# A change to a kernel

A Trainium2 kernel in raw Bass. Each change is traced through the code before it is run; then its result is given, and at the end why.

## The inputs

From the reference program:

~~~python
kernel_name = 'mk_dlrm_tower_d1_rec_r8_f29b60'
~~~

The reference program's inputs, by name, type and shape:

~~~text
r_dense_features: float32 [2048, 128]
ids: int32 [2048, 26]
tbl_0: float32 [1000, 128]
tbl_1: float32 [125000, 128]
tbl_2: float32 [12500, 128]
tbl_3: float32 [1250, 128]
tbl_4: float32 [12500, 128]
tbl_5: float32 [1000, 128]
tbl_6: float32 [1250, 128]
tbl_7: float32 [1000, 128]
tbl_8: float32 [1000, 128]
tbl_9: float32 [1000, 128]
tbl_10: float32 [12500, 128]
tbl_11: float32 [1000, 128]
tbl_12: float32 [1250, 128]
tbl_13: float32 [1250, 128]
tbl_14: float32 [1250, 128]
tbl_15: float32 [1000, 128]
tbl_16: float32 [1000, 128]
tbl_17: float32 [12500, 128]
tbl_18: float32 [1250, 128]
tbl_19: float32 [1250, 128]
tbl_20: float32 [1000, 128]
tbl_21: float32 [1000, 128]
tbl_22: float32 [1250, 128]
tbl_23: float32 [1000, 128]
tbl_24: float32 [1250, 128]
tbl_25: float32 [12500, 128]
W_top1: float32 [607, 512]
b_top1: float32 [512]
W_top2: float32 [512, 256]
b_top2: float32 [256]
W_top3: float32 [256, 1]
~~~

## The kernel

This version passes the check below.

~~~python
from contextlib import ExitStack
import numpy as np
import concourse.bass as bass
from concourse import mybir
F32 = mybir.dt.float32
F32R = mybir.dt.float32r
F16 = mybir.dt.float16
I32 = mybir.dt.int32
ALU = mybir.AluOpType
ACT = mybir.ActivationFunctionType
P = 128
TABLES = 26
N = TABLES + 1
B = 2048
HOT_ROWS = 1000
HOT = 9
ROWS = [1000, 125000, 12500, 1250, 12500, 1000, 1250, 1000, 1000, 1000, 12500, 1000, 1250, 1250, 1250, 1000, 1000,
        12500, 1250, 1250, 1000, 1000, 1250, 1000, 1250, 12500]
HOT_TABLES = [f for f in range(TABLES) if ROWS[f] == HOT_ROWS][:HOT]
GATHERED_TABLES = [f for f in range(TABLES) if f not in HOT_TABLES]
GATHERED = len(GATHERED_TABLES)
FEATURES = [0] + [1 + f for f in GATHERED_TABLES + HOT_TABLES]
HOT_FEATURE = 1 + GATHERED
HOT_P = 125
HOT_STEPS = HOT_ROWS // HOT_P
HOT_CUT = 112
TILE_COUNT = B // P
GROUP = 256
GROUPS = B // GROUP
TILES = GROUP // P
EMBED_SLOTS = 2 * TILES
SLOT_PLACES = N // HOT_STEPS
RAW_PLACES = TILES * SLOT_PLACES + 1
RING = 2
PAIR = 2
PAIR_ROWS = HOT * GROUPS // PAIR
HALF = N // 2
UNITS = HALF + 1
CHUNKS = 3
UNIT_P = UNITS * N // CHUNKS
H1, H2 = 512, 256
H1_CHUNKS, H2_CHUNKS = H1 // P, H2 // P
BLOCK = 4
TILE_BLOCKS = P // BLOCK
GROUP_BLOCKS = GROUP // BLOCK
ROUND_BLOCKS = 16
TILE_ROUNDS = TILE_BLOCKS // ROUND_BLOCKS
ROUNDS = TILES * TILE_ROUNDS
PER_BANK = 4
TILE_BANKS = -(-GATHERED // PER_BANK)
TRANSPOSE_USES = TILES * TILE_BANKS
EVEN_BANKS, ODD_BANKS = -(-TILE_BANKS // 2), TILE_BANKS // 2
SCRATCH = 4096
FIRST_IDS = 2 * TILES
MLP_USES = H1_CHUNKS + H2_CHUNKS + 1
STEPS = [
    "G0 Q0 H0 Q1 S0 M0 H1 G1 H2 W0 M1 Q2 W1 M2 H3 W2 Q3 Q4 W3 M3 D0".split(),
    "G0 Q0 H4 W4 M4 E0 Q1 H5 W5 G1 H6 Q2 M5 Q3 Q4 H7 H8 M6".split(),
]
LAST_STEPS = [
    "G0 Q0 S0 M0 Q1 G1 M1 M2 Q2 M3 D0 M4 Q3 M5 M6 Q4".split(),
    "G0 G1".split(),
]
FIRST_STEPS = "H0 Q0 H1 Q1 H2 H3 Q2 H4 H5 Q3 H6 H7 Q4 E0 H8".split()
def dlrm_tower(nc, dense_t, ids, hot_ids, row_numbers, tables, w1_dense, w1_again, w1_units, b1, w2, b2, w3, identity, late_rows, bounce, y):
    ctx = ExitStack()
    with ctx:
        def sb(name, shape, dtype):
            return ctx.enter_context(nc.sbuf_tensor(name, shape, dtype))
        def ps(name, shape):
            return ctx.enter_context(nc.psum_tensor(name, shape, F32))
        def sem(name):
            return ctx.enter_context(nc.semaphore(name))
        identity_sb = sb("identity_sb", [P, P], F32)
        late_sb = sb("late_sb", [P, HALF], I32)
        w1d_hi = sb("w1d_hi", [P, H1], F32R)
        w1d_lo = sb("w1d_lo", [P, H1], F32R)
        w1u_hi = sb("w1u_hi", [UNIT_P, CHUNKS, H1], F32R)
        w1u_lo = sb("w1u_lo", [UNIT_P, CHUNKS, H1], F32R)
        w2_hi = sb("w2_hi", [P, H1_CHUNKS, H2], F32R)
        w2_lo = sb("w2_lo", [P, H1_CHUNKS, H2], F32R)
        w3_sb = sb("w3_sb", [P, H2_CHUNKS], F32)
        b1_sb = sb("b1_sb", [P, H1_CHUNKS], F32)
        b2_sb = sb("b2_sb", [P, H2_CHUNKS], F32)
        ids_sb = sb("ids_sb", [P, TILE_COUNT, TABLES], I32)
        rows = sb("rows", [P, TILES, GATHERED, P], F32)
        dense_sb = sb("dense_sb", [P, 2, GROUP], F32)
        hot_ids_sb = sb("hot_ids_sb", [PAIR_ROWS, PAIR * GROUP], F16)
        selector = sb("selector", [PAIR_ROWS, PAIR_ROWS], F16)
        row_numbers_sb = sb("row_numbers_sb", [HOT_P, HOT_STEPS], F32)
        table_hi = sb("table_hi", [HOT_P, HOT, HOT_STEPS, P], F32R)
        table_lo = sb("table_lo", [HOT_P, HOT, HOT_STEPS, P], F32R)
        one_hot = sb("one_hot", [HOT_P, RING, HOT_STEPS, GROUP], F32R)
        embed_t = sb("embed_t", [P, EMBED_SLOTS, P, N], F32)
        units = sb("units", [P, 2, UNITS, GROUP_BLOCKS], F32)
        packed_hi = sb("packed_hi", [UNIT_P, BLOCK, CHUNKS, GROUP_BLOCKS], F32R)
        packed_lo = sb("packed_lo", [UNIT_P, BLOCK, CHUNKS, GROUP_BLOCKS], F32R)
        dense_hi = sb("dense_hi", [P, BLOCK, GROUP_BLOCKS], F32R)
        dense_lo = sb("dense_lo", [P, BLOCK, GROUP_BLOCKS], F32R)
        hidden1_hi = sb("hidden1_hi", [P, H1_CHUNKS, GROUP], F32R)
        hidden1_lo = sb("hidden1_lo", [P, H1_CHUNKS, GROUP], F32R)
        scratch = sb("scratch", [P, 4, GROUP], F32)
        hidden2_first = sb("hidden2_first", [P, GROUP], F32)
        y_sb = sb("y_sb", [P, TILE_COUNT], F32)
        def by_chunk(at):
            return at.rearrange("p (s c q) -> p s c q", s=BLOCK, c=CHUNKS)
        packed_raw = by_chunk(scratch[0:UNIT_P, 0:CHUNKS, :].rearrange("p c b -> p (c b)"))
        hidden1_raw = scratch[:, 0:2, :]
        last_packed_raw = by_chunk(rows[0:UNIT_P, 0, 0:2 * CHUNKS, :].rearrange("p c d -> p (c d)"))
        y_rows = scratch[0:TILE_COUNT, 0, 0:P]
        hidden2 = [hidden2_first[:, :], scratch[:, CHUNKS, :]]
        spare = [embed_t[0:HOT_P, slot].rearrange("p b f -> p (b f)") for slot in range(TILES, EMBED_SLOTS)]
        places = [x[:, at * HOT_STEPS * P:(at + 1) * HOT_STEPS * P] for x in spare for at in range(SLOT_PLACES)]
        places.append(scratch[0:HOT_P, :, :].rearrange("p c b -> p (c b)"))
        raw_tables = [places[k % RAW_PLACES].rearrange("p (j d) -> p j d", d=P) for k in range(HOT)]
        landing = [scratch[:, 0:2, :].rearrange("p c b -> p (c b)"), scratch[:, 2:4, :].rearrange("p c b -> p (c b)"),
                   units[:, 1].rearrange("p k q -> p (k q)")[:, 0:H1]]
        w1d_sb, w1a_sb = landing[0], landing[1]
        transpose_ps = ps("transpose_ps", [P, 2, PER_BANK, P])
        gram_ps = ps("gram_ps", [P, 2, 512])
        hot_ids_ps = ps("hot_ids_ps", [P, 512])
        hot_ps = ps("hot_ps", [P, 512])
        mlp_ps = ps("mlp_ps", [P, 2, 512])
        weights_loaded = sem("weights_loaded")
        pieces_loaded = sem("pieces_loaded")
        const_loaded = sem("const_loaded")
        late_loaded = sem("late_loaded")
        ids_loaded = [sem("first_ids_loaded"), sem("other_ids_loaded")]
        gathered = [[sem(f"gathered{i}_{u}") for u in range(TILE_BANKS)] for i in range(TILES)]
        dense_loaded = sem("dense_loaded")
        dense_placed = sem("dense_placed")
        raw_loaded = [sem(f"raw_loaded{k}") for k in range(HOT)]
        hi_split = sem("hi_split")
        lo_split = sem("lo_split")
        hot_ids_loaded = sem("hot_ids_loaded")
        selector_ready = sem("selector_ready")
        hot_ids_ready = sem("hot_ids_ready")
        one_hot_ready = sem("one_hot_ready")
        hot_ready = sem("hot_ready")
        hot_copied = sem("hot_copied")
        banks_zeroed = sem("banks_zeroed")
        weights_hi = sem("weights_hi")
        weights_lo = sem("weights_lo")
        w1_summed = sem("w1_summed")
        transposed = sem("transposed")
        even_copied = sem("even_copied")
        odd_copied = sem("odd_copied")
        gram_ready = sem("gram_ready")
        late_copied = sem("late_copied")
        early_copied = sem("early_copied")
        units_stored = sem("units_stored")
        units_packed = sem("units_packed")
        dense_split_hi = sem("dense_split_hi")
        dense_split_lo = sem("dense_split_lo")
        units_hi = sem("units_hi")
        units_lo = sem("units_lo")
        hidden1_split = sem("hidden1_split")
        mlp_ready = sem("mlp_ready")
        mlp_copied = sem("mlp_copied")
        y_stored = sem("y_stored")
        pieces = [(landing[c][0:UNIT_P], w1u_hi[:, c, :], w1u_lo[:, c, :]) for c in range(CHUNKS)]
        pieces.append((scratch[:, :, :], w2_hi[:, :, :], w2_lo[:, :, :]))
        pieces.append((w1d_sb, w1d_hi[:, :], w1d_lo[:, :]))
        def features(u):
            return range(1 + u * GATHERED // TILE_BANKS, 1 + (u + 1) * GATHERED // TILE_BANKS)
        def embed_slot(g, t2):
            return (TILES * g + t2) % EMBED_SLOTS
        def over_group(g, f):
            first = embed_slot(g, 0)
            return embed_t[:, first:first + TILES, :, f]
        def dense_group(g):
            return dense_sb[:, g % 2, :]
        def dense_columns(g):
            return dense_group(g).rearrange("p (q s) -> p s q", s=BLOCK)
        def gram_slot(i, first, last):
            return gram_ps[:, i % 2, 0:ROUND_BLOCKS * N].rearrange("p (q m) -> p q m", m=N)[:, :, first:last]
        def hot_bank(n):
            return hot_ps[:, 0:GROUP] if n % 2 == 0 else mlp_ps[:, 1, 0:GROUP]
        def bank_copies(tile, u):
            return tile * (EVEN_BANKS if u % 2 == 0 else ODD_BANKS) + u // 2 + 1
        def embed_source(t2, u):
            return transpose_ps[:, (t2 * TILE_BANKS + u) % 2, 0:len(features(u)), :]
        def embed_target(g, t2, u):
            f = features(u)
            return embed_t[:, embed_slot(g, t2), :, f[0]:f[-1] + 1].rearrange("p b n -> p n b")
        def unit_slot(buf, r, first, last):
            return units[:, buf, first:last, r * ROUND_BLOCKS:(r + 1) * ROUND_BLOCKS].rearrange("p k q -> p q k")
        block = ctx.enter_context(nc.Block())
        @block.sync
        def _(sp):
            def load_ids(part, tiles):
                sp.dma_start(ids_sb[:, tiles, :], ids[:, tiles, :]).then_inc(ids_loaded[part], 16)
            def load_dense(g):
                if g >= 2:
                    sp.wait_ge(dense_placed, g - 1)
                    sp.wait_ge(dense_split_lo, g - 1)
                sp.dma_start(dense_group(g), dense_t[:, g * GROUP:(g + 1) * GROUP]).then_inc(dense_loaded, 16)
            def load_hot_table(k):
                if k >= RAW_PLACES:
                    sp.wait_ge(lo_split, k - RAW_PLACES + 1)
                for p in (slice(0, HOT_CUT), slice(HOT_CUT, HOT_P)):
                    sp.dma_start(raw_tables[k][p],
                                 tables[HOT_TABLES[k]].rearrange("(p j) d -> p j d", p=HOT_P)[p]).then_inc(raw_loaded[k], 16)
            def pack(g, buf, landing):
                sp.wait_ge(early_copied, ROUNDS * (g + 1))
                sp.dma_start(bounce, units[:, buf].rearrange("p k q -> p (k q)")).then_inc(units_stored, 16)
                sp.wait_ge(units_stored, 16 * (g + 1))
                by_row = bounce.rearrange("(s n) x -> s (n x)", s=BLOCK)[:, 0:N * UNITS * GROUP_BLOCKS]
                sp.dma_start(landing.rearrange("p s c q -> p s (c q)"),
                             by_row.rearrange("s (p x) -> p s x", p=UNIT_P)).then_inc(units_packed, 16)
            load_ids(0, slice(0, FIRST_IDS))
            sp.dma_start(identity_sb[:, :], identity).then_inc(const_loaded, 16)
            sp.dma_start(row_numbers_sb[:, :], row_numbers).then_inc(const_loaded, 16)
            load_hot_table(0)
            load_hot_table(1)
            load_ids(1, slice(FIRST_IDS, TILE_COUNT))
            load_dense(0)
            sp.dma_start(late_sb[:, :], late_rows).then_inc(late_loaded, 16)
            for k in range(2, min(HOT, RAW_PLACES)):
                load_hot_table(k)
            sp.dma_start(b1_sb[:, :], b1).then_inc(weights_loaded, 16)
            sp.dma_start(b2_sb[:, :], b2).then_inc(weights_loaded, 16)
            sp.dma_start(w3_sb[:, :], w3).then_inc(weights_loaded, 16)
            for k in range(RAW_PLACES, HOT):
                load_hot_table(k)
            load_dense(1)
            sp.wait_ge(lo_split, HOT)
            for c in range(CHUNKS):
                sp.dma_start(pieces[c][0], w1_units.rearrange("(p c) h -> c p h", c=CHUNKS)[c]).then_inc(pieces_loaded, 16)
            sp.wait_ge(weights_lo, CHUNKS)
            sp.dma_start(scratch[:, :, :], w2.rearrange("(c p) h -> p c h", p=P)).then_inc(weights_loaded, 16)
            sp.wait_ge(weights_lo, CHUNKS + 1)
            sp.dma_start(w1d_sb, w1_dense).then_inc(weights_loaded, 16)
            sp.dma_start(w1a_sb, w1_again).then_inc(weights_loaded, 16)
            sp.wait_ge(weights_lo, len(pieces))
            for g in range(GROUPS - 1):
                if g + 2 < GROUPS:
                    load_dense(g + 2)
                pack(g, g % 2, packed_raw)
            sp.wait_ge(units_packed, 16 * (GROUPS - 1))
            pack(GROUPS - 1, 1, last_packed_raw)
            sp.wait_ge(mlp_copied, MLP_USES * GROUPS + 2)
            sp.dma_start(y.rearrange("(t p) c -> t (p c)", p=P), y_rows).then_inc(y_stored, 16)
            sp.wait_ge(y_stored, 16)
        @block.gpsimd
        def _(pool):
            def gather(tile):
                t2 = tile % TILES
                if tile == 0:
                    pool.wait_ge(ids_loaded[0], 16)
                elif tile == FIRST_IDS:
                    pool.wait_ge(ids_loaded[1], 16)
                for u in range(TILE_BANKS):
                    if tile >= TILES:
                        pool.wait_ge(transposed, TILE_BANKS * (tile - TILES) + u + 1)
                    for f in features(u):
                        table = GATHERED_TABLES[f - 1]
                        nc.gpsimd.indirect_dma_start(
                            rows[:, t2, f - 1, :], None, tables[table],
                            bass.IndirectOffsetOnAxis(ids_sb[:, tile, table:table + 1], 0)).then_inc(gathered[t2][u], 16)
            nc.gpsimd.dma_start(hot_ids_sb[:, :], hot_ids).then_inc(hot_ids_loaded, 16)
            for tile in range(TILE_COUNT):
                gather(tile)
        def next_tile(g, buf, t2):
            return (g, buf, 1) if t2 == 0 else (g + 1, 1 - buf, 0)
        @block.scalar
        def _(act):
            def embed_copy(g, buf, t2, u):
                act.wait_ge(transposed, TRANSPOSE_USES * g + t2 * TILE_BANKS + u + 1)
                nc.scalar.copy(embed_target(g, t2, u), embed_source(t2, u)).then_inc(even_copied, 1)
            def mlp_copy(g, buf, m):
                act.wait_ge(mlp_ready, MLP_USES * g + m + 1)
                src = mlp_ps[:, m % 2, 0:GROUP]
                if m < H1_CHUNKS:
                    if m >= 2:
                        act.wait_ge(hidden1_split, H1_CHUNKS * g + m - 1)
                    nc.scalar.activation(hidden1_raw[:, m % 2, :], src, ACT.Relu, bias=b1_sb[:, m:m + 1])
                    nc.scalar.activation(hidden1_hi[:, m, :], src, ACT.Relu, bias=b1_sb[:, m:m + 1]).then_inc(mlp_copied, 1)
                elif m < H1_CHUNKS + H2_CHUNKS:
                    c = m - H1_CHUNKS
                    nc.scalar.activation(hidden2[c].rearrange("p (q s) -> p s q", s=BLOCK),
                                         src.rearrange("p (s q) -> p s q", s=BLOCK),
                                         ACT.Relu, bias=b2_sb[:, c:c + 1]).then_inc(mlp_copied, 1)
                else:
                    nc.scalar.copy(y_sb[:, bass.ds(g * TILES, TILES)], src[:, 0:TILES]).then_inc(mlp_copied, 1)
            def dense_place(g):
                act.wait_ge(dense_loaded, 16 * (g + 1))
                if g >= 2:
                    act.wait_ge(gram_ready, ROUNDS * (g - 1))
                nc.scalar.copy(over_group(g, 0), dense_group(g).rearrange("p (t b) -> p t b", t=TILES)).then_inc(dense_placed, 1)
            def dense_upper(g):
                if g >= 1:
                    act.wait_ge(mlp_ready, MLP_USES * (g - 1) + H1_CHUNKS)
                nc.scalar.copy(dense_hi[:, :, :], dense_columns(g)).then_inc(dense_split_hi, 1)
            def units_upper(g, landing=packed_raw):
                act.wait_ge(units_packed, 16 * (g + 1))
                nc.scalar.copy(packed_hi[:, :, :, :], landing).then_inc(units_hi, 1)
            def late_columns(g, buf, r):
                act.wait_ge(gram_ready, ROUNDS * g + r + 1)
                nc.scalar.copy(unit_slot(buf, r, 0, UNITS), gram_slot(r, HALF, N)).then_inc(late_copied, 1)
            def hot_copy(g, k, buf):
                act.wait_ge(hot_ready, HOT * g + k + 1)
                out = over_group(g, HOT_FEATURE + k)
                nc.scalar.copy(out, hot_bank(k).rearrange("p (t b) -> p t b", t=TILES)).then_inc(hot_copied, 1)
            def group(g, buf, steps, mlp_before=True):
                for t2 in range(TILES):
                    for step, n in [(x[0], int(x[1:])) for x in steps[t2]]:
                        if step == "G":
                            late_columns(g, buf, t2 * TILE_ROUNDS + n)
                        elif step == "Q" and n % 2 == 0:
                            embed_copy(*next_tile(g, buf, t2), n)
                        elif step == "H":
                            hot_copy(g + 1, n, 1 - buf)
                        elif step == "E":
                            dense_place(g + 1)
                        elif step == "D":
                            dense_upper(g)
                        elif step == "S" and mlp_before:
                            units_upper(g - 1)
                        elif step == "M" and mlp_before:
                            mlp_copy(g - 1, 1 - buf, n)
                        elif step == "W" and not mlp_before and n < len(pieces):
                            weights_upper(n)
            act.sem_inc(mlp_copied, 1)
            def split_hi(k):
                act.wait_ge(raw_loaded[k], 16 * 2)
                nc.scalar.copy(table_hi[:, k], raw_tables[k]).then_inc(hi_split, 1)
            def weights_upper(n):
                if n < CHUNKS:
                    act.wait_ge(pieces_loaded, 16 * CHUNKS)
                elif n == CHUNKS:
                    act.wait_ge(weights_loaded, 16 * 4)
                else:
                    act.wait_ge(w1_summed, 1)
                loaded, hi, _ = pieces[n]
                nc.scalar.copy(hi, loaded).then_inc(weights_hi, 1)
            split_hi(0)
            for step, n in [(x[0], int(x[1:])) for x in FIRST_STEPS]:
                if step == "H":
                    if n + 1 < HOT:
                        split_hi(n + 1)
                    hot_copy(0, n, 0)
                elif step == "E":
                    dense_place(0)
                elif n % 2 == 0:
                    embed_copy(0, 0, 0, n)
            group(0, 0, STEPS, False)
            for i in range(GROUPS // 2 - 1):
                group(2 * i + 1, 1, STEPS)
                group(2 * i + 2, 0, STEPS)
            group(GROUPS - 1, 1, LAST_STEPS)
            units_upper(GROUPS - 1, last_packed_raw)
            for m in range(MLP_USES):
                mlp_copy(GROUPS - 1, 1, m)
            act.wait_ge(mlp_ready, MLP_USES * GROUPS + 1)
            nc.scalar.copy(y_rows, mlp_ps[0:TILE_COUNT, 1, 0:P]).then_inc(mlp_copied, 1)
        @block.vector
        def _(dve):
            def early_columns(g, buf, r):
                dve.wait_ge(late_copied, ROUNDS * g + r + 1)
                rows_taken = late_sb[:, None, :].to_broadcast([P, ROUND_BLOCKS, HALF])
                nc.vector.copy_predicated(unit_slot(buf, r, 1, UNITS), rows_taken, gram_slot(r, 0, HALF)).then_inc(
                    early_copied, 1)
            def make_one_hot(k):
                if k >= RING:
                    dve.wait_ge(hot_ready, k - RING + 1)
                if k % PAIR == 0:
                    dve.wait_ge(hot_ids_ready, k // PAIR + 1)
                ids = hot_ids_ps[0:HOT_P, None, k % PAIR * GROUP:(k % PAIR + 1) * GROUP]
                nc.vector.tensor_tensor(one_hot[:, k % RING], ids.to_broadcast([HOT_P, HOT_STEPS, GROUP]),
                                        row_numbers_sb[:, :, None].to_broadcast([HOT_P, HOT_STEPS, GROUP]),
                                        ALU.is_equal).then_inc(one_hot_ready, 1)
            def embed_copy(g, buf, t2, u):
                dve.wait_ge(transposed, TRANSPOSE_USES * g + t2 * TILE_BANKS + u + 1)
                nc.vector.tensor_copy(embed_target(g, t2, u), embed_source(t2, u)).then_inc(odd_copied, 1)
            def lower(whole, hi, lo):
                return nc.vector.tensor_tensor(lo, whole, hi.bitcast(F32), ALU.subtract)
            def split_lo(k):
                dve.wait_ge(hi_split, k + 1)
                lower(raw_tables[k], table_hi[:, k], table_lo[:, k]).then_inc(lo_split, 1)
            def dense_lower(g):
                dve.wait_ge(dense_split_hi, g + 1)
                lower(dense_columns(g), dense_hi[:, :, :], dense_lo[:, :, :]).then_inc(dense_split_lo, 1)
            def units_lower(g, landing=packed_raw):
                dve.wait_ge(units_hi, g + 1)
                lower(landing, packed_hi[:, :, :, :], packed_lo[:, :, :, :]).then_inc(units_lo, 1)
            def hidden1_lower(g, m):
                dve.wait_ge(mlp_copied, MLP_USES * g + m + 2)
                lower(hidden1_raw[:, m % 2, :], hidden1_hi[:, m, :], hidden1_lo[:, m, :]).then_inc(hidden1_split, 1)
            def group(g, buf, steps, mlp_before=True):
                for t2 in range(TILES):
                    for step, n in [(x[0], int(x[1:])) for x in steps[t2]]:
                        if step == "G":
                            early_columns(g, buf, t2 * TILE_ROUNDS + n)
                        elif step == "Q" and n % 2 == 1:
                            embed_copy(*next_tile(g, buf, t2), n)
                        elif step == "H" and HOT * (g + 1) + n + RING < GROUPS * HOT:
                            make_one_hot(HOT * (g + 1) + n + RING)
                        elif step == "D":
                            dense_lower(g)
                        elif step == "S" and mlp_before:
                            units_lower(g - 1)
                        elif step == "M" and mlp_before and n < H1_CHUNKS:
                            hidden1_lower(g - 1, n)
                        elif step == "W" and not mlp_before and n <= CHUNKS:
                            dve.wait_ge(weights_hi, n + 1)
                            lower(*pieces[n]).then_inc(weights_lo, 1)
                        elif step == "W" and not mlp_before and n == len(pieces):
                            dve.wait_ge(weights_hi, n)
                            lower(*pieces[n - 1]).then_inc(weights_lo, 1)
                        elif step == "W" and not mlp_before:
                            dve.wait_ge(weights_loaded, 16 * 6)
                            nc.vector.tensor_tensor(w1d_sb, w1d_sb, w1a_sb, ALU.add).then_inc(w1_summed, 1)
            nc.vector.memset(gram_ps[:, :, :], 0.0).then_inc(banks_zeroed, 1)
            dve.wait_ge(const_loaded, 16 * 2)
            nc.vector.tensor_copy(selector[:, :], identity_sb[0:PAIR_ROWS, 0:PAIR_ROWS]).then_inc(selector_ready, 1)
            make_one_hot(0)
            split_lo(0)
            make_one_hot(1)
            for step, n in [(x[0], int(x[1:])) for x in FIRST_STEPS]:
                if step == "H":
                    if n + 1 < HOT:
                        split_lo(n + 1)
                    make_one_hot(n + RING)
                elif step == "Q" and n % 2 == 1:
                    embed_copy(0, 0, 0, n)
            dve.wait_ge(late_loaded, 16)
            group(0, 0, STEPS, False)
            for i in range(GROUPS // 2 - 1):
                group(2 * i + 1, 1, STEPS)
                group(2 * i + 2, 0, STEPS)
            group(GROUPS - 1, 1, LAST_STEPS)
            units_lower(GROUPS - 1, last_packed_raw)
            for m in range(H1_CHUNKS):
                hidden1_lower(GROUPS - 1, m)
        @block.tensor
        def _(pe):
            odd_bank = {"tables": 0, "stages": 0}
            ids_bank = {"next": None}
            def transposes(g, buf, t2, u):
                tile = TILES * g + t2
                pe.wait_ge(gathered[t2][u], 16 * len(features(u)) * (g + 1))
                if u >= 2:
                    pe.wait_ge(even_copied if u % 2 == 0 else odd_copied, bank_copies(tile, u - 2))
                elif tile >= 1:
                    last = u + TILE_BANKS - 2
                    pe.wait_ge(even_copied if last % 2 == 0 else odd_copied, bank_copies(tile - 1, last))
                for i, f in enumerate(features(u)):
                    last = nc.tensor.transpose(transpose_ps[:, (t2 * TILE_BANKS + u) % 2, i, :], rows[:, t2, f - 1, :], identity_sb[:, :])
                last.then_inc(transposed, 1)
            def broadcast_ids(pair):
                if pair >= 1:
                    pe.wait_ge(one_hot_ready, PAIR * pair)
                ids_bank["next"] = None
                nc.tensor.matmul(hot_ids_ps[0:HOT_P, :],
                                 selector[:, pair:pair + 1].to_broadcast([PAIR_ROWS, HOT_P]), hot_ids_sb[:, :],
                                 start=True, stop=True).then_inc(hot_ids_ready, 1)
            def look_up(g, n):
                k = g * HOT + n
                spread_next_ids()
                pe.wait_ge(one_hot_ready, k + 1)
                if g == 0:
                    pe.wait_ge(lo_split, n + 1)
                if n == 0 and k >= 1:
                    pe.wait_ge(hot_copied, k)
                elif k >= 2:
                    pe.wait_ge(hot_copied, k - 1)
                if n % 2 == 1 and odd_bank["stages"]:
                    pe.wait_ge(mlp_copied, odd_bank["stages"])
                for step in range(HOT_STEPS):
                    for table in (table_hi, table_lo):
                        last = nc.tensor.matmul(hot_bank(n), table[:, n, step, :], one_hot[:, k % RING, step, :],
                                                start=(step == 0 and table is table_hi),
                                                stop=(step == HOT_STEPS - 1 and table is table_lo))
                last.then_inc(hot_ready, 1)
                if n % 2 == 1:
                    odd_bank["tables"] = k + 1
                if k % PAIR == 0 and k + PAIR < GROUPS * HOT:
                    ids_bank["next"] = k // PAIR + 1
            def spread_next_ids():
                if ids_bank["next"] is not None:
                    broadcast_ids(ids_bank["next"])
            def gram(g, buf, t2, n, first):
                r = t2 * TILE_ROUNDS + n
                if n == 0:
                    pe.wait_ge(even_copied, bank_copies(TILES * g + t2, TILE_BANKS - 1))
                    pe.wait_ge(odd_copied, bank_copies(TILES * g + t2, TILE_BANKS - 2))
                    pe.wait_ge(hot_copied, HOT * (g + 1))
                    pe.wait_ge(dense_placed, g + 1)
                if not (first and r < 2):
                    pe.wait_ge(early_copied, ROUNDS * g + r - 1)
                slot = embed_slot(g, t2)
                for q in range(ROUND_BLOCKS):
                    for s in range(BLOCK):
                        b = (n * ROUND_BLOCKS + q) * BLOCK + s
                        last = nc.tensor.matmul(gram_ps[32 * s:32 * s + N, r % 2, q * N:(q + 1) * N],
                                                embed_t[:, slot, b, :], embed_t[:, slot, b, :], start=True, stop=True)
                last.then_inc(gram_ready, 1)
            def three_products(out, w, x, start, stop):
                nc.tensor.matmul(out, w[0], x[0], start=start, stop=False)
                nc.tensor.matmul(out, w[0], x[1], start=False, stop=False)
                return nc.tensor.matmul(out, w[1], x[0], start=False, stop=stop)
            def mlp(g, buf, m):
                out = mlp_ps[:, m % 2, 0:GROUP]
                need = H1_CHUNKS + H2_CHUNKS if m == H1_CHUNKS + H2_CHUNKS else max(m - 1, 0)
                pe.wait_ge(mlp_copied, MLP_USES * g + need + 1)
                if m % 2 == 1:
                    pe.wait_ge(hot_copied, odd_bank["tables"])
                    odd_bank["stages"] = MLP_USES * g + m + 2
                if m < H1_CHUNKS:
                    h = slice(m * P, (m + 1) * P)
                    if m == 0:
                        pe.wait_ge(dense_split_lo, g + 1)
                    three_products(out, (w1d_hi[:, h], w1d_lo[:, h]), (dense_hi[:, :, :], dense_lo[:, :, :]), True, False)
                    if m == 0:
                        pe.wait_ge(units_lo, g + 1)
                    for c in range(CHUNKS):
                        last = three_products(out, (w1u_hi[:, c, h], w1u_lo[:, c, h]),
                                              (packed_hi[:, :, c, :], packed_lo[:, :, c, :]), False, c == CHUNKS - 1)
                elif m < H1_CHUNKS + H2_CHUNKS:
                    h = slice((m - H1_CHUNKS) * P, (m - H1_CHUNKS + 1) * P)
                    for c in range(H1_CHUNKS):
                        if m == H1_CHUNKS:
                            pe.wait_ge(hidden1_split, H1_CHUNKS * g + c + 1)
                        last = three_products(out, (w2_hi[:, c, h], w2_lo[:, c, h]),
                                              (hidden1_hi[:, c, :], hidden1_lo[:, c, :]), c == 0, c == H1_CHUNKS - 1)
                else:
                    for t in range(TILES):
                        for c in range(H2_CHUNKS):
                            last = nc.tensor.matmul(out[:, t:t + 1], hidden2[c][:, t * P:(t + 1) * P], w3_sb[:, c:c + 1],
                                                    start=(c == 0), stop=(c == H2_CHUNKS - 1))
                last.then_inc(mlp_ready, 1)
            def group(g, buf, steps, first=False):
                for t2 in range(TILES):
                    for step, n in [(x[0], int(x[1:])) for x in steps[t2]]:
                        if step == "G":
                            gram(g, buf, t2, n, first)
                        elif step == "Q":
                            transposes(*next_tile(g, buf, t2), n)
                        elif step == "H":
                            look_up(g + 1, n)
                        elif step == "M" and not first:
                            mlp(g - 1, 1 - buf, n)
                        if step in "GQM":
                            spread_next_ids()
            pe.wait_ge(const_loaded, 16 * 2)
            pe.wait_ge(selector_ready, 1)
            pe.wait_ge(hot_ids_loaded, 16)
            broadcast_ids(0)
            for step, n in [(x[0], int(x[1:])) for x in FIRST_STEPS]:
                if step == "H":
                    look_up(0, n)
                elif step == "Q":
                    transposes(0, 0, 0, n)
                    spread_next_ids()
            pe.wait_ge(banks_zeroed, 1)
            group(0, 0, STEPS, first=True)
            pe.wait_ge(weights_loaded, 16 * 6)
            pe.wait_ge(weights_lo, len(pieces))
            for i in range(GROUPS // 2 - 1):
                group(2 * i + 1, 1, STEPS)
                group(2 * i + 2, 0, STEPS)
            group(GROUPS - 1, 1, LAST_STEPS)
            for m in range(MLP_USES):
                mlp(GROUPS - 1, 1, m)
            pe.wait_ge(mlp_copied, MLP_USES * GROUPS + 1)
            nc.tensor.transpose(mlp_ps[0:TILE_COUNT, 1, 0:P], y_sb[:, :], identity_sb[:, :]).then_inc(mlp_ready, 1)
def unit_rows():
    def pair(i, j):
        i, j = min(i, j), max(i, j)
        return P + i * N - i * (i + 1) // 2 + (j - i - 1)
    seen, rows = set(), -np.ones((N, UNITS), int)
    for k in range(UNITS):
        for n in range(N):
            m = k - 1 if k and k <= n < k + HALF else HALF + k
            row = pair(FEATURES[n], FEATURES[m]) if n != m else -1
            if row not in seen | {-1}:
                seen.add(row)
                rows[n, k] = row
    assert len(seen) == N * (N - 1) // 2
    return rows.reshape(-1)
def by_partition(x):
    return np.ascontiguousarray(x.reshape(-1, P).T)
def kernel(**inputs):
    import concourse.bacc as bacc
    from concourse.bass_utils import run_bass_kernel_spmd
    a = {name: np.asarray(x) for name, x in inputs.items()}
    pairs = P + N * (N - 1) // 2
    w1 = a["W_top1"]
    where = unit_rows()
    w1_units = np.zeros((UNITS * N, H1), w1.dtype)
    w1_units[where >= 0] = w1[where[where >= 0]]
    late = np.zeros((BLOCK, 32, HALF), np.int32)
    for k in range(1, UNITS):
        late[:, k:k + HALF, k - 1] = 1
    given = {
        "dense_t": np.ascontiguousarray(a["r_dense_features"].T),
        "ids": np.ascontiguousarray(a["ids"].reshape(TILE_COUNT, P, TABLES).transpose(1, 0, 2)), "hot_ids": np.ascontiguousarray(a["ids"].T[HOT_TABLES].reshape(HOT, GROUPS, GROUP).transpose(1, 0, 2)).reshape(
            PAIR_ROWS, PAIR * GROUP),
        "row_numbers": np.arange(HOT_ROWS, dtype=np.float32).reshape(HOT_P, HOT_STEPS),
        **{f"table{f}": a[f"tbl_{f}"] for f in range(TABLES)},
        "w1_dense": np.ascontiguousarray(w1[0:P]), "w1_again": np.ascontiguousarray(w1[pairs:]), "w1_units": w1_units,
        "b1": by_partition(a["b_top1"]), "w2": a["W_top2"], "b2": by_partition(a["b_top2"]), "w3": by_partition(a["W_top3"]),
        "identity": np.eye(P, dtype=np.float32), "late_rows": late.reshape(P, HALF),
    }
    nc = bacc.Bacc("TRN2", target_bir_lowering=False, num_devices=1, dynamic_dma_scratch_size=SCRATCH)
    aps = {n: nc.dram_tensor(n, x.shape, mybir.dt.from_np(x.dtype), kind="ExternalInput").ap() for n, x in given.items()}
    y = nc.dram_tensor("y", (B, 1), F32, kind="ExternalOutput").ap()
    bounce = nc.dram_tensor("bounce", (P, UNITS * GROUP_BLOCKS), F32, kind="Internal").ap()
    tables = [aps.pop(f"table{f}") for f in range(TABLES)]
    dlrm_tower(nc, tables=tables, bounce=bounce, y=y, **aps)
    result = run_bass_kernel_spmd(nc, [given], core_ids=[0])
    return result.results[0]["y"]
~~~

## The check

Each version is built for the chip and then run in the instruction-level simulator with its race detector on. The run must end, and the outputs must be finite and agree with the reference within bounds. A version can fail by a data race, a semaphore race, a deadlock, NaN or inf, wrong values, a read of memory that it has not written, or a refusal by the build. The simulator fills memory that was never written with NaN and refuses most reads of bytes that still belong to an earlier tile.

## Change 1, to the kernel above

~~~diff
--- before.py
+++ after.py
@@ -101,13 +101,12 @@
         hidden1_lo = sb("hidden1_lo", [P, H1_CHUNKS, GROUP], F32R)
         scratch = sb("scratch", [P, 4, GROUP], F32)
         hidden2_first = sb("hidden2_first", [P, GROUP], F32)
-        y_sb = sb("y_sb", [P, TILE_COUNT], F32)
+        y_sb = sb("y_sb", [1, 2, GROUP], F32)
         def by_chunk(at):
             return at.rearrange("p (s c q) -> p s c q", s=BLOCK, c=CHUNKS)
         packed_raw = by_chunk(scratch[0:UNIT_P, 0:CHUNKS, :].rearrange("p c b -> p (c b)"))
         hidden1_raw = scratch[:, 0:2, :]
         last_packed_raw = by_chunk(rows[0:UNIT_P, 0, 0:2 * CHUNKS, :].rearrange("p c d -> p (c d)"))
-        y_rows = scratch[0:TILE_COUNT, 0, 0:P]
         hidden2 = [hidden2_first[:, :], scratch[:, CHUNKS, :]]
         spare = [embed_t[0:HOT_P, slot].rearrange("p b f -> p (b f)") for slot in range(TILES, EMBED_SLOTS)]
         places = [x[:, at * HOT_STEPS * P:(at + 1) * HOT_STEPS * P] for x in spare for at in range(SLOT_PLACES)]
@@ -152,12 +151,14 @@
         units_packed = sem("units_packed")
         dense_split_hi = sem("dense_split_hi")
         dense_split_lo = sem("dense_split_lo")
+        last_units_hi = sem("last_units_hi")
+        last_units_lo = sem("last_units_lo")
         units_hi = sem("units_hi")
         units_lo = sem("units_lo")
         hidden1_split = sem("hidden1_split")
         mlp_ready = sem("mlp_ready")
         mlp_copied = sem("mlp_copied")
-        y_stored = sem("y_stored")
+        y_stored = [sem(f"y_stored{i}") for i in range(2)]
         pieces = [(landing[c][0:UNIT_P], w1u_hi[:, c, :], w1u_lo[:, c, :]) for c in range(CHUNKS)]
         pieces.append((scratch[:, :, :], w2_hi[:, :, :], w2_lo[:, :, :]))
         pieces.append((w1d_sb, w1d_hi[:, :], w1d_lo[:, :]))
@@ -176,6 +177,10 @@
             return gram_ps[:, i % 2, 0:ROUND_BLOCKS * N].rearrange("p (q m) -> p q m", m=N)[:, :, first:last]
         def hot_bank(n):
             return hot_ps[:, 0:GROUP] if n % 2 == 0 else mlp_ps[:, 1, 0:GROUP]
+        def mlp_bank(g, m):
+            if g == GROUPS - 1 and 2 <= m < H1_CHUNKS:
+                return gram_ps[:, m % 2, 0:GROUP]
+            return mlp_ps[:, m % 2, 0:GROUP]
         def bank_copies(tile, u):
             return tile * (EVEN_BANKS if u % 2 == 0 else ODD_BANKS) + u // 2 + 1
         def embed_source(t2, u):
@@ -208,6 +213,9 @@
                 by_row = bounce.rearrange("(s n) x -> s (n x)", s=BLOCK)[:, 0:N * UNITS * GROUP_BLOCKS]
                 sp.dma_start(landing.rearrange("p s c q -> p s (c q)"),
                              by_row.rearrange("s (p x) -> p s x", p=UNIT_P)).then_inc(units_packed, 16)
+            def store_y(g):
+                sp.wait_ge(mlp_copied, MLP_USES * (g + 1) + 1)
+                sp.dma_start(y[g * GROUP:(g + 1) * GROUP, :].rearrange("b c -> c b"), y_sb[:, g % 2, :]).then_inc(y_stored[g % 2], 16)
             load_ids(0, slice(0, FIRST_IDS))
             sp.dma_start(identity_sb[:, :], identity).then_inc(const_loaded, 16)
             sp.dma_start(row_numbers_sb[:, :], row_numbers).then_inc(const_loaded, 16)
@@ -237,11 +245,14 @@
                 if g + 2 < GROUPS:
                     load_dense(g + 2)
                 pack(g, g % 2, packed_raw)
+                if g >= 1:
+                    store_y(g - 1)
+            store_y(GROUPS - 2)
             sp.wait_ge(units_packed, 16 * (GROUPS - 1))
             pack(GROUPS - 1, 1, last_packed_raw)
-            sp.wait_ge(mlp_copied, MLP_USES * GROUPS + 2)
-            sp.dma_start(y.rearrange("(t p) c -> t (p c)", p=P), y_rows).then_inc(y_stored, 16)
-            sp.wait_ge(y_stored, 16)
+            store_y(GROUPS - 1)
+            for stored in y_stored:
+                sp.wait_ge(stored, 16 * GROUPS // 2)
         @block.gpsimd
         def _(pool):
             def gather(tile):
@@ -270,7 +281,7 @@
                 nc.scalar.copy(embed_target(g, t2, u), embed_source(t2, u)).then_inc(even_copied, 1)
             def mlp_copy(g, buf, m):
                 act.wait_ge(mlp_ready, MLP_USES * g + m + 1)
-                src = mlp_ps[:, m % 2, 0:GROUP]
+                src = mlp_bank(g, m)
                 if m < H1_CHUNKS:
                     if m >= 2:
                         act.wait_ge(hidden1_split, H1_CHUNKS * g + m - 1)
@@ -282,7 +293,9 @@
                                          src.rearrange("p (s q) -> p s q", s=BLOCK),
                                          ACT.Relu, bias=b2_sb[:, c:c + 1]).then_inc(mlp_copied, 1)
                 else:
-                    nc.scalar.copy(y_sb[:, bass.ds(g * TILES, TILES)], src[:, 0:TILES]).then_inc(mlp_copied, 1)
+                    if g >= 2:
+                        act.wait_ge(y_stored[g % 2], 16 * (g // 2))
+                    nc.scalar.copy(y_sb[:, g % 2, :], src[0:1, :]).then_inc(mlp_copied, 1)
             def dense_place(g):
                 act.wait_ge(dense_loaded, 16 * (g + 1))
                 if g >= 2:
@@ -349,11 +362,11 @@
                 group(2 * i + 1, 1, STEPS)
                 group(2 * i + 2, 0, STEPS)
             group(GROUPS - 1, 1, LAST_STEPS)
-            units_upper(GROUPS - 1, last_packed_raw)
+            act.wait_ge(units_packed, 16 * GROUPS)
+            for c in range(CHUNKS):
+                nc.scalar.copy(packed_hi[:, :, c, :], last_packed_raw[:, :, c, :]).then_inc(last_units_hi, 1)
             for m in range(MLP_USES):
                 mlp_copy(GROUPS - 1, 1, m)
-            act.wait_ge(mlp_ready, MLP_USES * GROUPS + 1)
-            nc.scalar.copy(y_rows, mlp_ps[0:TILE_COUNT, 1, 0:P]).then_inc(mlp_copied, 1)
         @block.vector
         def _(dve):
             def early_columns(g, buf, r):
@@ -430,7 +443,9 @@
                 group(2 * i + 1, 1, STEPS)
                 group(2 * i + 2, 0, STEPS)
             group(GROUPS - 1, 1, LAST_STEPS)
-            units_lower(GROUPS - 1, last_packed_raw)
+            for c in range(CHUNKS):
+                dve.wait_ge(last_units_hi, c + 1)
+                lower(last_packed_raw[:, :, c, :], packed_hi[:, :, c, :], packed_lo[:, :, c, :]).then_inc(last_units_lo, 1)
             for m in range(H1_CHUNKS):
                 hidden1_lower(GROUPS - 1, m)
         @block.tensor
@@ -501,7 +516,7 @@
                 nc.tensor.matmul(out, w[0], x[1], start=False, stop=False)
                 return nc.tensor.matmul(out, w[1], x[0], start=False, stop=stop)
             def mlp(g, buf, m):
-                out = mlp_ps[:, m % 2, 0:GROUP]
+                out = mlp_bank(g, m)
                 need = H1_CHUNKS + H2_CHUNKS if m == H1_CHUNKS + H2_CHUNKS else max(m - 1, 0)
                 pe.wait_ge(mlp_copied, MLP_USES * g + need + 1)
                 if m % 2 == 1:
@@ -525,11 +540,40 @@
                         last = three_products(out, (w2_hi[:, c, h], w2_lo[:, c, h]),
                                               (hidden1_hi[:, c, :], hidden1_lo[:, c, :]), c == 0, c == H1_CHUNKS - 1)
                 else:
-                    for t in range(TILES):
-                        for c in range(H2_CHUNKS):
-                            last = nc.tensor.matmul(out[:, t:t + 1], hidden2[c][:, t * P:(t + 1) * P], w3_sb[:, c:c + 1],
-                                                    start=(c == 0), stop=(c == H2_CHUNKS - 1))
+                    for c in range(H2_CHUNKS):
+                        last = nc.tensor.matmul(out[0:1, :], w3_sb[:, c:c + 1], hidden2[c],
+                                                start=(c == 0), stop=(c == H2_CHUNKS - 1))
                 last.then_inc(mlp_ready, 1)
+            def last_mlp():
+                g = GROUPS - 1
+                pe.wait_ge(dense_split_lo, g + 1)
+                pe.wait_ge(mlp_copied, MLP_USES * g + 1)
+                for m in range(H1_CHUNKS):
+                    if m == 2:
+                        pe.wait_ge(early_copied, ROUNDS * GROUPS)
+                    h = slice(m * P, (m + 1) * P)
+                    three_products(mlp_bank(g, m), (w1d_hi[:, h], w1d_lo[:, h]), (dense_hi[:, :, :], dense_lo[:, :, :]), True, False)
+                for m in range(H1_CHUNKS):
+                    h = slice(m * P, (m + 1) * P)
+                    for c in range(CHUNKS):
+                        if m == 0:
+                            pe.wait_ge(last_units_lo, c + 1)
+                        last = three_products(mlp_bank(g, m), (w1u_hi[:, c, h], w1u_lo[:, c, h]),
+                                              (packed_hi[:, :, c, :], packed_lo[:, :, c, :]), False, c == CHUNKS - 1)
+                    last.then_inc(mlp_ready, 1)
+                for part in (range(H1_CHUNKS - 1), range(H1_CHUNKS - 1, H1_CHUNKS)):
+                    for m in range(H1_CHUNKS, H1_CHUNKS + H2_CHUNKS):
+                        if part[0] == 0:
+                            pe.wait_ge(mlp_copied, MLP_USES * g + m - H1_CHUNKS + 2)
+                        h = slice((m - H1_CHUNKS) * P, (m - H1_CHUNKS + 1) * P)
+                        for c in part:
+                            if m == H1_CHUNKS:
+                                pe.wait_ge(hidden1_split, H1_CHUNKS * g + c + 1)
+                            last = three_products(mlp_bank(g, m), (w2_hi[:, c, h], w2_lo[:, c, h]),
+                                                  (hidden1_hi[:, c, :], hidden1_lo[:, c, :]), c == 0, c == H1_CHUNKS - 1)
+                        if part[-1] == H1_CHUNKS - 1:
+                            last.then_inc(mlp_ready, 1)
+                mlp(g, 1, MLP_USES - 1)
             def group(g, buf, steps, first=False):
                 for t2 in range(TILES):
                     for step, n in [(x[0], int(x[1:])) for x in steps[t2]]:
@@ -561,10 +605,7 @@
                 group(2 * i + 1, 1, STEPS)
                 group(2 * i + 2, 0, STEPS)
             group(GROUPS - 1, 1, LAST_STEPS)
-            for m in range(MLP_USES):
-                mlp(GROUPS - 1, 1, m)
-            pe.wait_ge(mlp_copied, MLP_USES * GROUPS + 1)
-            nc.tensor.transpose(mlp_ps[0:TILE_COUNT, 1, 0:P], y_sb[:, :], identity_sb[:, :]).then_inc(mlp_ready, 1)
+            last_mlp()
 def unit_rows():
     def pair(i, j):
         i, j = min(i, j), max(i, j)
~~~

### Trace

1. Hunks in order.
- `y_sb` becomes [1, 2, 256] fp32; `y_rows` goes.
- New semaphores `last_units_hi`, `last_units_lo`; `y_stored` becomes two.
- `mlp_bank`: group 7, m = 2, 3 use `gram_ps` banks 0, 1.
- `store_y(g)`: waits on `mlp_copied`, stores a slot of `y_sb`.
- SP loop: `store_y(g - 1)` for g ≥ 1, `store_y(GROUPS - 2)` after the loop, `store_y(7)`, final waits.
- ACT `mlp_copy`: new `src`, wait on `y_stored`, one-partition copy.
- ACT and DVE tails: the last units are split per chunk; the final `y_rows` copy goes.
- PE: w3 matmul with operands swapped; `last_mlp` replaces the loop and the final transpose.

Constants: GROUPS = 8, MLP_USES = 7, ROUNDS = 4, H1_CHUNKS = 4.

2. Does every `store_y` appear once? The loop `range(GROUPS - 1)` runs g = 0..6 and stores groups 0..5. Then come 6 and 7. Slot 0 gets 0, 2, 4, 6 and slot 1 gets 1, 3, 5, 7, so each semaphore reaches 64. The final wait is `16 * GROUPS // 2` = 64, which matches.

3. `mlp_copied` values. It starts at 1 from `act.sem_inc`, and copy (g, m) brings it to 7g + m + 2. Copy (g, 6) gives 7g + 8 = `MLP_USES * (g + 1) + 1`: 8 for g = 0, 29 for g = 3, 57 for g = 7. The removed copy gave 58, and only the removed SP wait used that value.

4. Can the new SP waits close a cycle? The order is `load_dense(g+2)`, `pack(g)`, `store_y(g-1)`.
- `store_y(g-1)` needs copy (g-1, 6), which is M6, the last step of group g.
- ACT in group g needs `units_packed` 16g from `pack(g-1)`, and `dense_loaded` 16(g+2) at E0 from `load_dense(g+1)`. Both are issued in SP trip g-1.
- Copy (g-1, 6) waits on `y_stored` for `store_y(g-3)`, issued in trip g-2.
- Trip 6: `store_y(5)` needs M6 of group 6. `store_y(6)` needs M6 in `LAST_STEPS[0]` of group 7, which needs `pack(6)` (issued) and `store_y(4)` (trip 5).
- `pack(7)` follows and needs `early_copied` 32 from the Gram rounds of group 7, which do not need `pack(7)`.

Nothing waits on a later SP line.

5. Reuse of a `y_sb` slot. `act.wait_ge(y_stored[g % 2], 16 * (g // 2))` gives 16 for g = 2 (store 0), 16 for g = 3 (store 1), and 48 for g = 7 (stores 1, 3, 5). The Trainium skill ("DMA: Bandwidth & Descriptors") warns that two DMAs in flight on one semaphore can fill each other's count. Store g follows copy (g, 6), which follows the full count of store g-2, so each semaphore has one DMA in flight. The DRAM ranges `y[256g:256g+256]` are disjoint and contiguous.

6. The w3 matmul. lhsT is `w3_sb[:, c:c + 1]` [128, 1], rhs is `hidden2[c]` [128, 256], and both are fp32 in SBUF. `out[0:1, :]` is [1, 256] in one bank, `mlp_ps` bank 0 for m = 6. `hidden2` is written through `"p (q s) -> p s q"`, so column b = 4q + s is in batch order, the order `store_y` needs. `need` = 6 gives a wait for 7g + 7, which is copy (g, 5), so both chunks are written and the read of bank 0 by copy (g, 4) is done. ACT reads only partition 0, which the matmul wrote.

7. `last_mlp`, dense products. Is any bank still being read?
- `dense_split_lo` ≥ 8 comes from D0 of `LAST_STEPS`.
- `mlp_copied` ≥ 50 is copy (6, 6), which frees both `mlp_ps` banks.
- The dropped `hot_copied` wait concerned `hot_bank` on bank 1. The last odd lookup is k = 70, and `gram(7, …)` already waited for `hot_copied` ≥ 72.
- For m = 2, `early_copied` ≥ 32 is DVE's last read of `gram_ps`, and each early copy waits on the matching `late_copied`, so ACT's reads are covered too.

8. Written-bits. Four groups are open at once, in `mlp_ps` 0, 1 and `gram_ps` 0, 1. `gram_ps` is [128, 2, 512] fp32, 2 KiB per slot. The Trainium skill ("PSUM — Partial Sum Buffer") says a first matmul clears bits only in its own bank, and that two groups open at once in the same bank × quadrant cannot both set `first_mm`. Each group here has its own bank and its own `start=True` over 128 partitions. No Gram matmul follows.

9. Chunked split of `packed_hi` and `packed_lo`.
- ACT waits for `units_packed` ≥ 128, the eighth pack. 128 is the total of all eight packs, which keeps that count exact.
- Could the overwrite meet group 6's readers? ACT waited for `mlp_ready` up to 49 in copy (6, 6), past mlp (6, 0..3). DVE's `units_lower(6)` precedes mlp (6, 0) through `units_lo` ≥ 7.
- DVE waits for `last_units_hi` ≥ c + 1, and PE for `last_units_lo` ≥ c + 1 at m = 0; that wait also gates m = 1..3, issued later.
- Chunk c occupies elements 192s + 64c + q, so ACT writing chunk 1 touches no byte of chunk 0 that DVE or PE reads.
- `units_hi` and `units_lo` stop at 7, and `mlp(7, 1, 6)` does not wait on them.

10. `mlp_ready` in the tail. Units give 50, 51, 52, 53, matching ACT's 49 + m + 1. While ACT reads `mlp_ps` bank 0 at 50, PE writes banks `mlp_ps` 1 and `gram_ps` 0, 1, which are different banks. ACT's wait at m = 2 is `hidden1_split` ≥ 29, which DVE gives after `mlp_copied` 51.

11. Layer 2 in two parts.
- Part (0, 1, 2), m = 4: waits for `mlp_copied` ≥ 51 (copy m = 0, frees bank 0) and `hidden1_split` 29, 30, 31.
- Part (0, 1, 2), m = 5: waits for 52 (copy m = 1, frees bank 1).
- Part (3): m = 4 waits for split 32 and increments `mlp_ready` to 54; m = 5 increments it to 55.
- `mlp(7, 1, 6)` waits for 56 and increments `mlp_ready` to 56, the value ACT's m = 6 expects.

The starts, at c = 0, are in separate banks. ACT's reads of `gram_ps` for m = 2, 3 have no PE writer left after 52 and 53.

12. `scratch` aliases. `hidden1_raw` (slots 0, 1) and `hidden2[1]` (slot 3) are written as before. `pack(6)` lands in slots 0..2 after `early_copied` 28, unchanged, and the `store_y` lines only delay SP. `pack(g)` for g ≥ 2 also follows copy (g-2, 6). Removing `y_rows` removes one alias. SBUF grows from 64 B to 2048 B per partition; the total is not formed here.

13. Weighing. No race, cycle or count mismatch turned up. The riskiest new access is PE's write into `gram_ps` banks 0 and 1, closed by `pe.wait_ge(early_copied, ROUNDS * GROUPS)`. Next is the reuse of a `y_sb` slot, closed by the `y_stored` wait. The remaining doubt is SBUF space in an already dense layout, which would be a refusal at build. The forecast is a pass.

Verdict before the run: it passes the check (chance of passing: 82 in 100).

### Result

The version passed the check. It also gave the right result on a Trainium2 chip.

## Why change 1 passed

A near version failed with a semaphore race:

~~~text
SemaphoreRace: Activation (I-1344) waits for semaphore $156 y_stored >= 16, which can be met by SP (I-107) (incremented it to 16) and also by SP (I-116) (incremented it to 32): on hardware the wait may pass after either.
~~~

From that version to this one:

~~~diff
--- before.py
+++ after.py
@@ -159,5 +159,5 @@
         mlp_ready = sem("mlp_ready")
         mlp_copied = sem("mlp_copied")
-        y_stored = sem("y_stored")
+        y_stored = [sem(f"y_stored{i}") for i in range(2)]
         pieces = [(landing[c][0:UNIT_P], w1u_hi[:, c, :], w1u_lo[:, c, :]) for c in range(CHUNKS)]
         pieces.append((scratch[:, :, :], w2_hi[:, :, :], w2_lo[:, :, :]))
@@ -216,5 +216,5 @@
             def store_y(g):
                 sp.wait_ge(mlp_copied, MLP_USES * (g + 1) + 1)
-                sp.dma_start(y[g * GROUP:(g + 1) * GROUP, :].rearrange("b c -> c b"), y_sb[:, g % 2, :]).then_inc(y_stored, 16)
+                sp.dma_start(y[g * GROUP:(g + 1) * GROUP, :].rearrange("b c -> c b"), y_sb[:, g % 2, :]).then_inc(y_stored[g % 2], 16)
             load_ids(0, slice(0, FIRST_IDS))
             sp.dma_start(identity_sb[:, :], identity).then_inc(const_loaded, 16)
@@ -252,5 +252,6 @@
             pack(GROUPS - 1, 1, last_packed_raw)
             store_y(GROUPS - 1)
-            sp.wait_ge(y_stored, 16 * GROUPS)
+            for stored in y_stored:
+                sp.wait_ge(stored, 16 * GROUPS // 2)
         @block.gpsimd
         def _(pool):
@@ -294,5 +295,5 @@
                 else:
                     if g >= 2:
-                        act.wait_ge(y_stored, 16 * (g - 1))
+                        act.wait_ge(y_stored[g % 2], 16 * (g // 2))
                     nc.scalar.copy(y_sb[:, g % 2, :], src[0:1, :]).then_inc(mlp_copied, 1)
             def dense_place(g):
~~~

The exposed place is the reuse of a `y_sb` slot: copy (g, 6) on ScalarE overwrites slot g % 2, which `store_y(g - 2)` reads. The deciding rule is in the Trainium skill ("DMA: Bandwidth & Descriptors"): two DMAs in flight on one semaphore can fill each other's count, so a wait for only part of their total does not show which of them has landed. The message agrees.

The near version counted all stores on one `y_stored` and waited for `16 * (g - 1)`, which is 16 at g = 2. I-1344 is likely that wait, and I-107 and I-116 are likely `store_y(0)` and `store_y(1)`. Store 1 is issued at `mlp_copied` 15, with no wait on `y_stored` before it. No wait on `y_stored` orders the two stores, so the wait for 16 can be met by either, as the message says.

Here `act.wait_ge(y_stored[g % 2], 16 * (g // 2))` counts stores of one slot only. The next store on that semaphore waits for `mlp_copied` 7g + 8, which the guarded copy itself gives. Each semaphore thus has one DMA in flight, and ends at 64.

The other new hazard, PE writing `gram_ps` in `last_mlp`, is closed by `pe.wait_ge(early_copied, ROUNDS * GROUPS)`, which is 32.

The trace in hindsight. Step 5 decided it, with the rule that the near version broke; step 7 closed the `gram_ps` reuse.

Step 4 says "copy (g-1, 6), which is M6, the last step of group g". That holds for g = 1..6 under `STEPS`. In group 7, M6 stands in `LAST_STEPS[0]`, with Q4, G0 and G1 after it. The step's later line on `store_y(6)` has this right, so its finding stands.

Step 12 left SBUF space open. The build accepted the growth of `y_sb` from 64 B to 2048 B, which settles that doubt.

To carry over. When a change stores from rotating buffer slots by DMA and an engine waits on the count before overwriting a slot, check that each later DMA's increment of that semaphore is ordered after the wait or after the increments that the wait counts. One semaphore per slot, with the next store gated behind the guarded write, closes it.
